# A change to a kernel

A Trainium2 kernel in raw Bass. Each change is traced through the code before it is run; then its result is given, and at the end why.

## The inputs

From the reference program:

~~~python
kernel_name = 'mk_macaron_d1_jaxref_r8_beb9ea'
_drawn_inputs = setup_inputs
def setup_inputs(seed: int=0):
    np.random.seed(seed)
    _w = jnp.asarray
    def _L0_attn_setup():
        import jax, jax.numpy as jnp
        import numpy as np
        D_MODEL = 128
        N_HEAD = 16
        HEAD_DIM = D_MODEL // N_HEAD
        EPS = 1e-06
        B, T = (4, 128)
        def _eml(x, agg, eps=EPS):
            return jnp.log(jnp.abs(x) + eps) - jnp.log(agg + eps)
        def _split_heads(t):
            b, s, _ = t.shape
            return t.reshape(b, s, N_HEAD, HEAD_DIM).transpose(0, 2, 1, 3)
        key = jax.random.key(seed)
        k0, k1, k2, k3 = jax.random.split(key, 4)
        x = jax.random.normal(k0, (B, T, D_MODEL), dtype=jnp.float32)
        bound = 0.1 / np.sqrt(D_MODEL)
        w_qkv = jax.random.uniform(k1, (3 * D_MODEL, D_MODEL), jnp.float32, -bound, bound)
        w_ky = jax.random.uniform(k2, (D_MODEL, D_MODEL), jnp.float32, -bound, bound)
        w_proj = jax.random.uniform(k3, (D_MODEL, D_MODEL), jnp.float32, -bound, bound)
        return {'x': x, 'w_qkv': w_qkv, 'w_ky': w_ky, 'w_proj': w_proj}
    _L0_attn_in = _L0_attn_setup()
    def _L0_ffn_setup():
        import jax, jax.numpy as jnp
        import numpy as np
        S, N, D, F, E = (256, 8, 128, 512, 8)
        STD = 0.02
        key = jax.random.key(seed)
        ks = jax.random.split(key, 5)
        x = jax.random.normal(ks[0], (S, N, D), dtype=jnp.float32)
        Wg = jax.random.normal(ks[1], (E, D), dtype=jnp.float32) * STD
        W1 = jax.random.normal(ks[2], (E, F, D), dtype=jnp.float32) * STD
        b1 = jnp.zeros((E, F), dtype=jnp.float32)
        W2 = jax.random.normal(ks[3], (E, D, F), dtype=jnp.float32) * STD
        b2 = jnp.zeros((E, D), dtype=jnp.float32)
        return {'x': x, 'Wg': Wg, 'W1': W1, 'b1': b1, 'W2': W2, 'b2': b2}
    _L0_ffn_in = _L0_ffn_setup()
    _d = {'L0_attn_x': _L0_attn_in['x'], 'L0_attn_w_qkv': _L0_attn_in['w_qkv'], 'L0_attn_w_ky': _L0_attn_in['w_ky'], 'L0_attn_w_proj': _L0_attn_in['w_proj'], 'L0_ffn_Wg': _L0_ffn_in['Wg'], 'L0_ffn_W1': _L0_ffn_in['W1'], 'L0_ffn_b1': _L0_ffn_in['b1'], 'L0_ffn_W2': _L0_ffn_in['W2'], 'L0_ffn_b2': _L0_ffn_in['b2']}
    _x0 = _d['L0_attn_x']
    _d['L0_attn_x'] = jax.random.normal(jax.random.fold_in(jax.random.key(seed), 1), (4, 512, 128), dtype=_x0.dtype)
    del _x0
    return _d
def setup_inputs(seed=0):
    import zlib
    import numpy as np
    out = dict(_drawn_inputs(seed))
    spreads = {'L0_ffn_b1': (0.0, 0.8), 'L0_ffn_b2': (0.0, 0.457)}
    factors = {'L0_attn_w_qkv': 8.0,
     'L0_attn_w_ky': 8.0,
     'L0_attn_w_proj': 8.0,
     'L0_ffn_Wg': 2.965,
     'L0_ffn_W1': 5.925,
     'L0_ffn_W2': 5.367}
    for name, (base, spread) in spreads.items():
        noise = np.random.default_rng([zlib.crc32(name.encode()), seed]).standard_normal(out[name].shape)
        drawn = base * np.exp(spread * noise) if base else spread * noise
        out[name] = jnp.asarray(drawn.astype(out[name].dtype))
    for name, factor in factors.items():
        out[name] = (out[name] * factor).astype(out[name].dtype)
    return out
~~~

## The kernel

This version passes the check below. Parts that the changes do not touch are left out, as marked.

~~~python
import numpy as np
import concourse.bass as bass
from concourse import mybir
from contextlib import ExitStack
P = 128
NT = 16
NB, TB = 4, 4
SEQ = TB * P
E, F = 8, 512
FC = F // P
W1_W = F + FC
RING = 4
FETCHED, FASTER = 4, 7
NS = NT + E - 1
H, HD = 16, 8
HP = H // 2
TERMS = 3
Q_TERMS = (0, 0, 1, 1, 0, 2, 1, 2)
K_TERMS = (0, 1, 0, 1, 2, 0, 2, 1)
PRODUCTS = len(Q_TERMS)
KROWS = HD * PRODUCTS
# ... lines 22 to 24 left out
SCALE = float(1.0 / np.sqrt(HD))
# ... lines 26 to 28 left out
STEPS = NB * HP
LAG = HP + 4
# ... lines 31 to 39 left out
QUAD = 32
PJ_BANK = 4
SLOTS = (slice(0, 2), slice(2, 4), slice(4, 6))
TWO_SLOTS = LAG
AV_BANK = 6
QV_BANK = 6
WEIGH_TILES = (0, 1, 3, 2)
AO_COL = 256
J_OFF = {0: 0, 3: 512, 1: 640, 2: 1024}
HEAD_W = 1280
STACK_DMAS = 16 * PRODUCTS
A_AT = HP - 1
R_AT = A_AT + 1
Q_AT = R_AT + 1
C_AT = LAG + HP - 1
V_AT = C_AT + 1
N_AT = LAG + HP + 1
T_AT = N_AT + 1
P_AT = T_AT + 1
X_AT = P_AT + 1
END_STEP = (NB - 1) * HP + X_AT + 2
LN_PARTS = ((0, 0, 2), (0, 2, 4), (1, 0, 1), (1, 1, 4), (2, 0, 3), (2, 3, 4))
PROJECTIONS = ((0, 0), (1, 0), (2, 0), (0, 1), (1, 1), (2, 1), (0, 2), (0, 3), (1, 2), (1, 3), (2, 2), (2, 3))
STACKS = ((0, 1), (1, 2), (2, 3), (3, 4), (4, 5), (5, 6), (6, 8), (8, 10), (10, 12))
FIRST_PROJECTIONS = 3
FIRST_ROWS = 2
# ... lines 66 to 71 stand in the diff
TURN_BANK = ((0, 1, 0, 1), (0, 1, 0, 7), (7, 7, 0, 1))
def part_no(r, i):
    return r * len(ROUTE_TILES[0]) + i + 1
def leaving(v):
    return v - 3 if v % 2 == 1 and 0 <= v - 3 < STEPS else None
def fills_before(s):
    return 3 * min(s, STEPS) + 3 * max(0, min(s - LAG, STEPS))
def a_fill(s, g):
    return fills_before(s) + (2 * g + 1 if s >= LAG else g)
def b_fill(v, g):
    return fills_before(v + LAG) + (2 * g if v + LAG < STEPS else g)
FILLS = [(kind, s - (LAG if kind else 0), g) for s in range(STEPS + LAG) for g in range(3)
         for kind in (1, 0) if 0 <= s - (LAG if kind else 0) < STEPS]
# ... lines 85 to 91 stand in the diff
    return 8 * min(s, LAG) + 2 * max(s - LAG, 0)
def directs_before(s):
# ... lines 94 to 106 stand in the diff
    ds = bass.ds
    ctx = ExitStack()
    with ctx:
        def sb(name, shape, dt=f32):
            return ctx.enter_context(nc.sbuf_tensor(name, shape, dt))
        def sem(name):
            return ctx.enter_context(nc.semaphore(name))
        X = sb("X", [P, NT, P])
        R1 = sb("R1", [P, 8192])
        W1 = R1[:, 0:RING * W1_W].rearrange("p (r n) -> p r n", r=RING)
        W2 = R1[:, RING * W1_W:RING * W1_W + E * F]
        XN2 = R1[:, 0:2048].rearrange("p (n d) -> p n d", n=NT)
        XNT2 = R1[:, 2048:4096]
        REM = R1[:, 4096:5120].rearrange("p (r n) -> p r n", r=2)
        WB = R1[:, 0:5120].rearrange("p (r n) -> p r n", r=2)
        QP3 = R1[:, 5120:5888].bitcast(bf16).rearrange("p (t n) -> p t n", t=TERMS)
        AOT = R1[:, 5888:6400]
        AO = R1[:, 6400:6976].rearrange("p (i h c) -> p i h c", i=TB, h=H)
        NUM = R1[:, 6976:7488].rearrange("p (i h c) -> p i h c", i=TB, h=H)
        OT = R1[:, 7488:8000]
        QREM = OT
        stats = R1[:, 8000:8096].rearrange("p (n s) -> p n s", n=NT)
        mv = R1[:, 8096:8128].rearrange("p (n s) -> p n s", n=NT)
# ... lines 130 to 140 left out
        TC = R3[:, 20992:20992 + NT * TERMS * NS // 2].bitcast(bf16)\
# ... lines 142 to 144 left out
        RH = R3[:, 22528:23552].bitcast(bf16).rearrange("p (n r) -> p n r", n=NT)
# ... lines 146 to 148 left out
        HT = R3[:, 8960:9984].rearrange("p (r n) -> p r n", r=2)
# ... lines 150 to 166 left out
        QT = sb("QT", [P, NT, P])
        VF = sb("V", [P, NT * H * (HD + 1) + QUAD])
        V = VF[:, 0:NT * H * (HD + 1)].rearrange("p (n h c) -> p n h c", n=NT, h=H)
# ... lines 170 to 197 left out
        agg = sb("agg", [P, TB, 2, STEPS])
# ... lines 199 to 204 left out
        PS = ctx.enter_context(nc.psum_tensor("PS", [P, 8, 512], f32))
# ... lines 206 to 272 left out
        s_qps = sem("scaled_q_stacked")
# ... lines 274 to 276 left out
        s_mag = sem("magnitudes_of_act_ready")
# ... lines 278 to 282 left out
        s_aot = sem("av_out_of_psum")
        s_aotp = sem("av_transposed")
        s_ao = sem("av_copied")
# ... lines 286 to 320 left out
        def _(sp):
# ... lines 322 to 369 left out
            def scaled_q_stack(b):
                if b == 1:
                    sp.wait_ge(s_stk[6], STACK_DMAS)
                if b >= 2:
                    sp.wait_ge(s_pb, 6 * HP * (b - 1))
                for term, ready in enumerate((s_qhi, s_qmid, s_qlo)):
                    sp.wait_ge(ready, b + 1)
                    for t in rows_of(Q_TERMS, term):
                        sp.dma_start(QPS[stack_rows(t), (b + 1) % 2, :, :], QP3[:, term, :])\
                            .then_inc(s_qps, 16)
# ... lines 380 to 400 left out
            sp.wait_ge(s_pb, 6 * STEPS)
# ... lines 402 to 405 left out
            sp.wait_ge(s_aotp, STEPS // 2)
# ... lines 407 to 416 left out
        def _(pool):
# ... lines 418 to 490 left out
            def fetch_in_slot(r, t):
# ... lines 492 to 494 left out
                elif t < FASTER:
                    pool.wait_ge(s_up, r * NS + t - FETCHED)
                elif k == 0:
                    pool.wait_ge(s_y, r * NS + 3 * n + 1)
                elif k == 1:
                    pool.wait_ge(s_vx, r * NT + 3 * n + 4)
                elif k == 2:
# ... lines 502 to 526 left out
            for m in range(2):
                pool.tensor_copy(WH[:, m, :].rearrange("p (half r q) -> p half r q", half=2, r=2 * HD),
                                 WA[:, WCOL[m], :].rearrange("p (r half q) -> p half r q", half=2, r=2 * HD))\
# ... lines 530 to 547 left out
            def scale_q(b):
# ... lines 549 to 551 left out
                for i in range(TB):
                    q = QT[:, b * TB + i, :].rearrange("p (par d pair) -> p par d pair", par=2, d=HD)
                    r = spread(t4[:, i * H:(i + 1) * H].rearrange(
                        "p (par o pair) -> p par o pair", par=2, o=1), 2, HD)
                    pool.tensor_tensor(q, q, r, ALU.mult).then_inc(s_qsc, 1)
            def query_part(b, part):
                t0, t4, s_, u_, p_, den = (rt[:, j, :] for j in range(6))
                if part == 0:
# ... lines 560 to 564 left out
                link(pool.tensor_scalar(p_, p_, (1.0 / 5.0, 1.0 / 3.0, 1.0)[part - 1], None, ALU.add))
                if part == 3:
                    link(pool.tensor_tensor(p_, p_, s_, ALU.mult))
                    pool.tensor_scalar(ckf(b), p_, 2.0, None, ALU.mult).then_inc(s_ck, 1)
            def value_sums(b):
                if b == 0:
                    for i in (2, 3, 8):
                        pool.wait_ge(s_stk[i], STACK_DMAS)
# ... lines 573 to 575 left out
                of = [V[:, b * TB + i, :, 0:HD] for i in range(3)]
# ... lines 577 to 591 left out
            def scaled_q_terms(b):
                pool.wait_ge(s_qrem, b + 1)
                if b:
                    pool.wait_ge(s_qps, STACK_DMAS * b)
# ... lines 596 to 598 left out
            def normalise(b):
# ... lines 600 to 602 left out
                pool.wait_ge(s_ao, HP * (b + 1))
                if b == NB - 1:
                    pool.tensor_tensor(numf, numf, aof[:, :, 0:HD], ALU.add).then_inc(s_sum, 1)
                    return
                den = rt[:, 5, :]
                pool.tensor_tensor(den, den, aof[:, :, HD], ALU.add).then_inc(s_den, 1)
                link(pool.tensor_tensor(numf, numf, aof[:, :, 0:HD], ALU.add))
                pool.wait_ge(s_drec, b + 1)
                pool.tensor_tensor(numf, numf, spread(den.rearrange("p (n o) -> p n o", o=1), 2, HD),
# ... lines 612 to 621 left out
                    pattern = [[0, 2], [-1, P]]
                pool.affine_select(out=diagonal, in_=diagonal, compare_op=ALU.is_ge, fill=0.0, base=0,
                                   pattern=pattern, channel_multiplier=1).then_inc(s_clip, 1)
            def lower_triangle(v):
                pool.wait_ge(s_ln, 2 * v + 2)
                diagonal = weights(v)[:, :, J_OFF[2]:J_OFF[2] + P]
                pool.affine_select(out=diagonal, in_=diagonal, compare_op=ALU.is_ge, fill=0.0, base=0,
                                   pattern=[[0, 2], [1, P]], channel_multiplier=-1).then_inc(s_low, 1)
            def terms(s):
                m = s - 1 + FIRST_PROJECTIONS
                if s == 1:
                    second_term(2)
                    third_term(2)
                if 0 < s < A_AT:
                    second_term(m)
                    third_term(m)
                elif s == A_AT:
                    second_term(m)
                elif s == R_AT:
                    third_term(m - 1)
                    second_term(m)
                elif s == Q_AT:
                    third_term(m - 1)
# ... lines 645 to 651 stand in the diff
                    if at == (R_AT if b else A_AT):
                        agg_sums(b)
                    if at == R_AT and not LAG <= s < STEPS:
                        scale_q(b)
                    if at == Q_AT + (b in MIDDLE):
                        scaled_q_terms(b)
                    if at == (C_AT - 4 if b else C_AT - 5):
                        value_sums(b)
                    if at == V_AT:
                        key_counts(b)
                    if at == N_AT and s >= STEPS:
                        normalise(b)
                terms(s)
                for b in range(NB):
                    at = s - b * HP
                    if b in MIDDLE:
                        if at in (Q_AT + 2, Q_AT + 3, Q_AT + 4, Q_AT + 6):
                            query_part(b, min(at - Q_AT - 2, QUERY_PARTS - 1))
                    elif at == Q_AT:
                        for part in range(QUERY_PARTS):
                            query_part(b, part)
                if LAG <= s < STEPS:
                    for g in DIRECT:
# ... lines 675 to 682 left out
            pool.wait_ge(s_pa, TB * STEPS)
# ... lines 684 to 688 left out
        def _(act):
# ... lines 690 to 693 left out
            def deviations(part):
                _, b0, b1 = LN_PARTS[part]
                act.wait_ge(s_var, part + 1)
# ... lines 697 to 708 left out
            def gelu(r, s, k):
                act.wait_ge(s_up, s + (r * NS + 1))
                for c in range(FC):
                    if c == 0 and (not isinstance(s, int) or s >= 2):
                        act.wait_ge(s_dn, s + (r * NS - 1))
                    last = act.activation(HT[:, k % 2, c * P:(c + 1) * P],
                                          PS[:, k % 2, c * P:(c + 1) * P], ACT.Gelu,
                                          bias=W1[:, k, F + c:F + c + 1])
                last.then_inc(s_h, 1)
# ... lines 718 to 746 left out
            def first_term(m):
                u, c = m // 2, m % 2
                act.wait_ge(s_pj, m + 1)
                if u == 4:
                    for i in range(2):
                        act.wait_ge(s_stk0[i], STACK_DMAS)
                        act.wait_ge(s_stk[i], STACK_DMAS)
                if u == 5:
                    for i in (2, 3):
                        act.wait_ge(s_stk[i], STACK_DMAS)
# ... lines 757 to 785 left out
            def after(s):
                if s == 0:
                    for t in range(FIRST_ROWS):
                        q_rows(t)
                    first_term(2)
                if s == 2:
                    copy_xnt(1, 3, 4, XNT2)
                if s + FIRST_PROJECTIONS < len(PROJECTIONS):
                    first_term(s + FIRST_PROJECTIONS)
                if FIRST_ROWS <= s < NT // 2:
                    q_rows(s)
                if not LAG <= s < STEPS - 1:
                    late(s)
            def late(s):
                for b in range(NB):
                    if s == b * HP + T_AT:
                        act.wait_ge(s_ot, b + 1)
                        act.wait_ge(s_qlo, min(b + 2, NB))
                        act.activation(OT, PS[:, 7, :], ACT.Copy).then_inc(s_otc, 1)
            def exponentials(s, g):
                act.wait_ge(s_read, dve_reads(a_fill(s, g)))
                for i, at in Y_TILES[g]:
                    for par in range(2):
                        e = CL[g][:, par, at:at + (i + 1) * P]
                        act.activation(e, e, ACT.Exp, scale=SCALE,
                                       accum_out=aggf[:, ds(s + (2 * i + par) * STEPS, 1)])\
# ... lines 812 to 818 stand in the diff
            def direct_exponentials(s, g):
                act.wait_ge(s_pa, 6 * s + 2 * (g + 1))
                if s == LAG:
                    act.wait_ge(s_e, exps_before(LAG))
                else:
                    act.wait_ge(s_asum, directs_before(s - 1) + g)
                act.activation(CL[g][:, :, :], PS[:, SLOTS[slot(a_fill(s, g))], 0:Y_N[g]], ACT.Exp, scale=SCALE)\
                    .then_inc(s_exq, 1)
            def magnitudes(v):
                act.wait_ge(s_pb, 6 * v + 6)
                if v < 3:
                    act.wait_ge(s_read, dve_reads(b_fill(v, 0)))
                else:
                    act.wait_ge(s_av, TB * ((v - 3) // 2) + 4)
                act.activation(weights(v)[:, :, 2 * SEQ:HEAD_W], PS[:, SLOTS[slot(b_fill(v, 2))], 0:SEG_N[2]],
                               ACT.Abs).then_inc(s_mag, 1)
            def scaled_q(b):
                act.wait_ge(s_qt, b + 1)
                act.wait_ge(s_qps, STACK_DMAS * b)
                act.activation(QP3[:, 0, :], PS[:, 7, :], ACT.Copy).then_inc(s_qhi, 1)
            def av_out(v):
                act.wait_ge(s_av, TB * (v // 2 + 1))
                if v == 0:
                    act.wait_ge(s_stk[7], STACK_DMAS)
                else:
                    act.wait_ge(s_aotp, v // 2)
                act.activation(AOT, PS[:, AV_BANK, :], ACT.Copy).then_inc(s_aot, 1)
            for s in range(END_STEP):
                v = s - LAG
                if LAG <= s < STEPS:
                    for b in MIDDLE:
                        if s - b * HP == Q_AT + 1:
                            scaled_q(b)
                    if leaving(v) is not None:
                        av_out(leaving(v))
                    if v:
                        logs(v - 1, 1)
                    logs(v, 0)
                    if s > LAG:
                        late(s - 1)
                    direct_exponentials(s, 1)
                    exponentials(s, 0)
                    magnitudes(v)
                    direct_exponentials(s, 2)
                else:
                    if s > STEPS and leaving(v) is not None:
                        av_out(leaving(v))
                    if 1 <= v <= STEPS:
# ... lines 867 to 872 stand in the diff
                after(s)
                for b in range(2):
                    if s == TURN_AT[b]:
                        copy_xnt(2, b, b + 1, XNT1)
                if s == TURN_AT[2] + 1:
                    copy_xnt(2, 2, 3, XNT1)
                if s == LN_EARLY:
                    deviations(4)
                if s == LN_EARLY + 1:
                    normal_rows(0, 6, 3)
            copy_xnt(2, 3, 4, XNT1)
            deviations(5)
            tables(EXP_AND_LN)
            normal_rows(6, 12, 3)
            normal_rows(12, 16, 4)
            ffn(1)
        @block.vector
        def _(dve):
            done = [0]
            def mark(ins, times=1):
                done[0] += times
                ins.then_inc(s_dve, 1)
            def settle():
# ... lines 896 to 899 left out
            def moments(b):
                for n in range(b * TB, (b + 1) * TB):
                    mark(dve.bn_stats(stats[:, n, :], X[:, n, :]))
                settle()
                for n in range(b * TB, (b + 1) * TB):
                    mark(dve.bn_aggr(mv[:, n, :], stats[:, n, :]))
            def variance(part):
                _, b0, b1 = LN_PARTS[part]
# ... lines 908 to 910 left out
            def inverse(part):
                k, b0, b1 = LN_PARTS[part]
                var, std, inv, tmp = (lnt[:, j, b0 * TB:b1 * TB] for j in range(4))
                dve.wait_ge(s_std, part + 1)
# ... lines 915 to 922 left out
            def deviation(part):
                variance(part)
                inverse(part)
            def normal_rows(part, xn):
                _, b0, b1 = LN_PARTS[part]
# ... lines 928 to 930 left out
            def layer_norm(part, xn):
                deviation(part)
                normal_rows(part, xn)
# ... lines 934 to 941 left out
            def of_part(bank, n0, n1):
                return PS[:, bank, n0 * E:n1 * E].rearrange("p (n e) -> p n e", n=n1 - n0)
            def route_scores(r, i):
                n0, n1 = ROUTE_TILES[r][i]
                n, part = n1 - n0, part_no(r, i)
# ... lines 947 to 951 left out
                dve.wait_ge(s_sc, part)
                link(dve.reduce_max(mx_, scores, axis=AX))
                dve.tensor_tensor(sh_, scores, over_e(mx_), ALU.subtract).then_inc(s_sh, 1)
                dve.wait_ge(s_sh, part)
# ... lines 956 to 961 left out
            def route_ranks(r, i):
# ... lines 963 to 966 left out
                link(dve.tensor_tensor(posm_, of_part(RANK_BANKS[r][i], n0, n1), oh_, ALU.mult))
                link(dve.reduce_sum(posf[:, n0:n1], posm_, axis=AX))
            def slot_map(r):
                count = PS[:, RANK_BANKS[r][-1], NT * E:NT * E + E]
# ... lines 971 to 1046 left out
            def reloaded(b):
                dve.wait_ge(s_xg[b], 16)
                moments(b)
            def loaded(b):
                dve.wait_ge(s_x[b], 16)
                moments(b)
# ... lines 1053 to 1073 left out
            def v_rows(t):
                dve.wait_ge(s_qc, t + 1)
                for k in range(2):
                    dve.tensor_copy(V[:, 2 * t + k, :, 0:HD],
# ... lines 1078 to 1095 left out
            def clip_scores(s, g):
# ... lines 1097 to 1100 left out
                mask = MA[:, Y_MASK[g]:Y_MASK[g] + n].rearrange("p (o n) -> p o n", o=1)
                dve.scalar_tensor_tensor(
                    out=CL[g][:, :, :], in0=PS[:, SLOTS[slot(a_fill(s, g))], 0:n], scalar=-CLIP,
                    in1=spread(mask, 1, 2), op0=ALU.max, op1=ALU.min).then_inc(s_read, 1)
            def abs_scores(v, g):
                n, at = SEG_N[g], 512 * g
                dve.wait_ge(s_pb, 6 * v + 2 * (g + 1))
                if v == 2 and g == 0:
                    for i in (2, 3, 4, 5, 8):
                        dve.wait_ge(s_stk[i], STACK_DMAS)
                elif v >= 3:
                    dve.wait_ge(s_av, TB * ((v - 3) // 2) + (1, 3, 4)[g])
                mask = MB[:, SEG_MASK[g]:SEG_MASK[g] + n].rearrange("p (o n) -> p o n", o=1)
                dve.tensor_tensor(
                    weights(v)[:, :, at:at + n].bitcast(i32),
                    PS[:, SLOTS[slot(b_fill(v, g))], 0:n].bitcast(i32),
                    spread(mask, 1, 2), ALU.bitwise_and).then_inc(s_read, 1)
            def direct_sums(s, g):
                dve.wait_ge(s_clip, directs_before(s) + g)
                for i, at in Y_TILES[g]:
                    last = dve.reduce_sum(agg[:, i, :, s:s + 1].rearrange("p r o -> p (r o)"),
                                          CL[g][:, :, at:at + (i + 1) * P], axis=AX)
                last.then_inc(s_asum, 1)
# ... lines 1124 to 1135 stand in the diff
                dve.wait_ge(s_ck, b + 1)
                if b:
                    dve.wait_ge(s_ot, b)
                dve.tensor_tensor(NUM.rearrange("p i h c -> p (i h) c"),
# ... lines 1140 to 1149 stand in the diff
            def after(s):
                for b in range(NB):
                    at = s - b * HP
                    if at == R_AT:
                        dve.wait_ge(s_apre, b + 1)
                        dve.reciprocal(rt[:, 0:2, :], rt[:, 0:2, :]).then_inc(s_arec, 1)
                    if at == Q_AT and b not in MIDDLE:
                        scaled_q_terms(b)
                m = s - 1 + FIRST_PROJECTIONS
                if s == 1:
                    remainder(2)
                    dve.wait_ge(s_c, 9)
                    for t in range(FIRST_ROWS):
                        v_rows(t)
                if s and m < len(PROJECTIONS):
                    remainder(m)
                if FIRST_ROWS < s <= NT // 2:
                    v_rows(s - 1)
                for b in range(NB):
                    at = s - b * HP
                    if at == V_AT:
                        v_prefix(b)
                    if b == NB - 1 and at == N_AT:
                        dve.wait_ge(s_dpre, 1)
                        dve.wait_ge(s_ao, HP * NB)
                        den = rt[:, 5, :]
                        link(dve.tensor_tensor(den, den, AO.rearrange("p i h c -> p (i h) c")[:, :, HD],
                                               ALU.add))
                        dve.reciprocal(den, den).then_inc(s_drec, 1)
                        numf = NUM.rearrange("p i h c -> p (i h) c")
                        dve.wait_ge(s_sum, 1)
                        dve.wait_ge(s_drec, NB)
# ... lines 1182 to 1187 stand in the diff
                xb = X[:, b * TB:(b + 1) * TB, :]
                dve.tensor_tensor(xb, PS[:, 7, :].rearrange("p (n d) -> p n d", n=TB), xb,
                                  ALU.add).then_inc(s_xr, 1)
                dve.wait_ge(s_xr, b + 1)
            def den_reciprocal(b):
                dve.wait_ge(s_den, b + 1)
                dve.reciprocal(rt[:, 5, :], rt[:, 5, :]).then_inc(s_drec, 1)
            def full_step(s):
                v = s - LAG
                abs_scores(v, 0)
                for b in MIDDLE:
                    if s - b * HP == Q_AT + 1:
                        scaled_q_terms(b)
                if v:
                    direct_sums(s - 1, 1)
                for b in range(NB - 1):
                    if s - b * HP == N_AT + 1:
                        den_reciprocal(b)
                if v and s % HP == 0:
                    direct_sums(s - 1, 2)
                clip_scores(s, 0)
                between(s, 0)
                abs_scores(v, 1)
                if v and s % HP:
                    direct_sums(s - 1, 2)
                between(s, 1)
                if leaving(v) is not None:
                    heads_out(leaving(v))
                after(s)
            def between(s, g):
                for b in range(NB):
# ... lines 1219 to 1229 stand in the diff
                    dve.wait_ge(s_lo, 12)
                if LAG <= s < STEPS:
                    full_step(s)
                    continue
                if s == STEPS:
# ... lines 1235 to 1241 stand in the diff
                    if s < STEPS:
                        clip_scores(s, g)
                    between(s, g)
                after(s)
                if s == LN_EARLY - 1:
                    variance(4)
                if s == LN_EARLY:
                    inverse(4)
                    route_scores(1, 0)
            variance(5)
            route_ranks(1, 0)
            dve.wait_ge(s_std, 6)
            dve.reciprocal(lnt[:, 2, (NB - 1) * TB:], lnt[:, 1, (NB - 1) * TB:]).then_inc(s_linv, 1)
            route_scores(1, 1)
            route_ranks(1, 1)
            ffn(1)
        @block.tensor
        def _(pe):
            def turn(k, g):
                if k == 0:
                    pe.wait_ge(s_x[g], 16)
                if k == 2:
# ... lines 1264 to 1266 left out
                for j in range(TB):
# ... lines 1268 to 1270 left out
                    last = pe.transpose(PS[:, TURN_BANK[k][g], j * P:(j + 1) * P],
                                        (XN2 if k == 1 else X)[:, n, :], ident[:, :])
                last.then_inc(s_tp, 1)
            def gate(r, i, n0, n1):
                for n in range(n0, n1):
                    if n % TB == 0:
                        pe.wait_ge(s_xnt, 2 * NB * r + n // TB + 1)
                    last = pe.matmul(PS[:, SCORE_BANKS[r][i], n * E:(n + 1) * E], XNT1[:, n * P:(n + 1) * P],
                                     WC[:, :], start=True, stop=True)
                if n1 == ROUTE_TILES[r][i][1]:
                    last.then_inc(s_sc, 1)
            def ranks(r, i):
# ... lines 1283 to 1285 left out
                pe.matmul(PS[:, RANK_BANKS[r][i], n0 * E:end * E], utri[:, :], oh[:, n0:end, :],
                          start=True, stop=False)
                for n in range(end - 1):
                    first = max(n + 1, n0)
                    last = pe.matmul(PS[:, RANK_BANKS[r][i], first * E:end * E], onesb[:, :],
                                     spread(oh[:, n:n + 1, :], 1, end - first), start=False,
                                     stop=n == end - 2)
                last.then_inc(s_rk, 1)
            def idle_products(n, bank=6):
                for _ in range(n):
                    pe.matmul(PS[:, bank, :], onesb[:, :],
                              spread(onesb[:, :].rearrange("p (o n) -> p o n", o=1), 1, TB),
                              start=True, stop=True)
            def slot_tokens(r):
                pe.wait_ge(s_ti, r + 1)
                pe.wait_ge(s_tin, r + 1)
                for k, (n0, n1) in enumerate(ROW_PARTS):
                    pe.wait_ge(s_rh, len(ROW_PARTS) * r + k + 1)
                    for n in range(n0, n1):
                        last = pe.matmul(PS[:, INDEX_BANK, 0:2 * NT], RH[:, n, :],
                                         TI[:, n, :, :].rearrange("p k t -> p (k t)"),
                                         start=k == 0 and n == n0, stop=n == NT - 1)
                last.then_inc(s_ix, 1)
            def slot_coefficients(r):
                pe.wait_ge(s_tc, r + 1)
                for n in range(NT):
                    last = pe.matmul(PS[:, COEF_BANK, 0:TERMS * NS], RH[:, n, :], TC[:, n, :, :],
                                     start=n == 0, stop=n == NT - 1)
                last.then_inc(s_cf, 1)
# ... lines 1315 to 1321 left out
            def up(r, s, e):
# ... lines 1323 to 1327 left out
                for c in range(FC):
                    last = pe.matmul(PS[:, s % 2, c * P:(c + 1) * P],
                                     W1[:, s % RING, c * P:(c + 1) * P],
                                     XT[:, ds(e * (-P) + P * s, P)], start=True, stop=True)
                last.then_inc(s_up, 1)
            def down(r, s, e):
# ... lines 1334 to 1336 left out
                for c in range(FC):
                    last = pe.matmul(PS[:, 6 + s % 2, 0:P], HT[:, s % 2, c * P:(c + 1) * P],
                                     W2[:, ds(e * F + c * P, P)], start=c == 0, stop=c == FC - 1)
                last.then_inc(s_dn, 1)
            def ring_uses(k):
                return len(range(k, NS, RING))
            def ffn(r):
                idle_products((10, 12)[r])
                slot_tokens(r)
                idle_products((20, 14)[r])
# ... lines 1347 to 1384 left out
            def q_v_rows(t):
# ... lines 1386 to 1390 left out
                for k in range(2):
                    n = 2 * t + k
                    last = pe.matmul(PS[:, QV_BANK + t % 2, k * 2 * P:(k + 1) * 2 * P],
                                     XNT2[:, n * P:(n + 1) * P], WA[:, 0:2, :], start=True, stop=True)
                last.then_inc(s_qv, 1)
            pe.wait_ge(s_wa, 16)
            idle_products(44, INDEX_BANK)
            turn(1, 0)
            pe.wait_ge(s_xnt, NB + 1)
            pe.wait_ge(s_wh, 2)
            for m in range(2):
                project(m)
            for t in range(FIRST_ROWS):
                q_v_rows(t)
            project(2)
            for b in range(1, NB - 1):
                turn(1, b)
            pe.wait_ge(s_xnt, 2 * NB - 1)
            pe.wait_ge(s_c, 9)
            def slot_free(n):
                if n == 3 * TWO_SLOTS:
                    pe.wait_ge(s_hi, 12)
                    pe.wait_ge(s_rem, 12)
                elif n >= 2:
                    before = n - (2 if n < 3 * TWO_SLOTS else 3)
                    kind, of, g = FILLS[before]
                    if kind == 0 and direct(of, g):
                        pe.wait_ge(s_exq, directs_before(of) + g)
                    elif kind == 1 and by_act(of, g):
# ... lines 1420 to 1427 stand in the diff
                for i, at in Y_TILES[g]:
                    for par in range(2):
                        rows = slice(64 * par, 64 * par + KROWS)
                        last = pe.matmul(PS[:, SLOTS[slot(n)], :][:, par, at:at + (i + 1) * P],
                                         QS[rows, hp, (b * TB + i) * P:(b * TB + i + 1) * P],
                                         YS[rows, hp, b * SEQ:b * SEQ + (i + 1) * P], start=True, stop=True)
                        if (i, at) == Y_TILES[g][-1]:
                            last.then_inc(s_pa, 1)
            def scores_b(v, g):
                b, hp, n = v // HP, v % HP, b_fill(v, g)
                slot_free(n)
                at = 0
                for j in SEG_J[g]:
                    w = SEQ - j * P
                    for par in range(2):
                        rows = slice(64 * par, 64 * par + KROWS)
                        last = pe.matmul(PS[:, SLOTS[slot(n)], :][:, par, at:at + w],
                                         KS[rows, hp, (b * TB + j) * P:(b * TB + j + 1) * P],
                                         QPS[rows, (b + 1) % 2, hp, j * P:SEQ], start=True, stop=True)
                        if j == SEG_J[g][-1]:
                            last.then_inc(s_pb, 1)
                    at += w
# ... lines 1450 to 1460 stand in the diff
                    for par in range(2):
                        quad = QUAD * (2 * par + u % 2)
                        head = ((b * TB + j) * H + par * HP + u % HP) * (HD + 1)
                        last = pe.matmul(PS[quad:quad + QUAD, AV_BANK, j * P:SEQ],
                                         VF[:, head:head + QUAD],
                                         weights(u)[:, par, J_OFF[j]:J_OFF[j] + SEQ - j * P],
                                         start=piece == 0, stop=piece == TB - 1)
# ... lines 1468 to 1479 stand in the diff
                if part == 0:
                    if b + 1 < NB:
                        pe.wait_ge(s_qrem, b + 2)
                    if b:
                        pe.wait_ge(s_xr, b)
                    if b == NB - 1:
                        pe.wait_ge(s_xnt, 2 * NB + 2)
                    pe.matmul(PS[:, 7, :], tri[:, :], V[:, b * TB:(b + 1) * TB, :, 0:HD], start=True, stop=False)
                else:
                    pe.wait_ge(s_vs, b + 1)
                    pe.matmul(PS[:, 7, P:2 * P], ones[:, :], V[:, b * TB:b * TB + 1, :, 0:HD], start=False, stop=False)
                    pe.matmul(PS[:, 7, 2 * P:SEQ], ones[:, :], VS, start=False, stop=True).then_inc(s_cv, 1)
            def after(s):
                if s != 1 and s + FIRST_PROJECTIONS < len(PROJECTIONS):
                    project(s + FIRST_PROJECTIONS)
                if s == 2:
                    pe.wait_ge(s_qc, 2)
                    pe.wait_ge(s_vc, 4)
                    turn(1, NB - 1)
                if FIRST_ROWS <= s < NT // 2:
                    q_v_rows(s)
                if s == NT // 2 + 1:
                    pe.wait_ge(s_qc, NT // 2)
                    pe.wait_ge(s_vc, NT)
                for b in range(NB):
                    at = s - b * HP
                    if at == Q_AT:
# ... lines 1507 to 1509 left out
                        for i in range(TB):
                            last = pe.transpose(PS[:, 7, i * P:(i + 1) * P], QT[:, b * TB + i, :],
                                                ident[:, :])
                        last.then_inc(s_qt, 1)
                if not LAG <= s < STEPS - 1:
                    late(s)
            def late(s):
                for b in range(NB):
                    at = s - b * HP
                    if at == T_AT:
                        pe.wait_ge(s_num, b + 1)
                        for i in range(TB):
                            last = pe.transpose(PS[:, 7, i * P:(i + 1) * P],
                                                NUM[:, i, :, :].rearrange("p h c -> p (h c)"), ident[:, :])
                        last.then_inc(s_ot, 1)
                    if at == P_AT:
                        pe.wait_ge(s_otc, b + 1)
                        for i in range(TB):
                            last = pe.matmul(PS[:, 7, i * P:(i + 1) * P], OT[:, i * P:(i + 1) * P],
                                             WA[:, 4, :], start=True, stop=True)
                        last.then_inc(s_pr, 1)
            for s in range(END_STEP):
                v = s - LAG
                if s == 0:
                    for i in range(2):
                        pe.wait_ge(s_stk0[i], STACK_DMAS)
                if s == HP // 2:
                    for i in range(2):
                        pe.wait_ge(s_stk[i], STACK_DMAS)
                for i, (m0, _) in enumerate(STACKS):
                    which, b = PROJECTIONS[m0]
                    if i >= 2 and (v if which == 2 else s) == b * HP:
                        pe.wait_ge(s_stk[i], STACK_DMAS)
                if 0 <= v < STEPS and v % HP == 0:
                    pe.wait_ge(s_qps, STACK_DMAS * (v // HP + 1))
                for g in range(3):
                    if g == 2 and s == LN_EARLY:
                        idle_products(3, RANK_BANKS[1][0])
                    if LAG <= s < STEPS:
# ... lines 1549 to 1552 left out
                        if g == 0 and s % 2 == 0 and s > LAG:
# ... lines 1554 to 1563 left out
                    else:
                        if g == 2 and leaving(v) is not None:
                            weighed_t(leaving(v))
                        if 0 <= v < STEPS:
                            scores_b(v, g)
                        if g == 0 and leaving(v) is not None:
                            weigh(leaving(v), 2)
                            weigh(leaving(v), 3)
                        if g == 0 and leaving(v + 1) is not None:
                            weigh(leaving(v + 1), 0)
                        if s == 2 and g == 2:
                            project(1 + FIRST_PROJECTIONS)
                        if s < STEPS:
                            scores_a(s, g)
                        if g == 2 and leaving(v + 1) is not None:
                            weigh(leaving(v + 1), 1)
                    if s % HP == C_AT % HP and 0 <= s - C_AT < STEPS:
                        for k in ((0,), (1,), ())[g]:
                            v_prefix((s - C_AT) // HP, k)
                after(s)
                if s == TURN_AT[0]:
                    pe.wait_ge(s_xr, NB - 1)
                    turn(2, 0)
                if s == TURN_AT[1]:
                    pe.wait_ge(s_xnt, 2 * NB + 1)
                    turn(2, 1)
                if s == TURN_AT[2]:
                    slot_free(fills_before(END_STEP) + 1)
# ... lines 1592 to 1597 stand in the diff
                    idle_products(6)
                if s == LN_EARLY + 1:
                    idle_products(3)
                if s == LN_EARLY + 2:
                    ranks(1, 0)
                    gate(1, 1, 8, 12)
            pe.wait_ge(s_ao, STEPS)
            pe.wait_ge(s_aot, STEPS // 2)
            turn(2, 3)
            idle_products(3)
            gate(1, 1, 12, 16)
            idle_products(5)
            ranks(1, 1)
            ffn(1)
def kernel(L0_attn_x, L0_attn_w_qkv, L0_attn_w_ky, L0_attn_w_proj, L0_ffn_Wg, L0_ffn_W1, L0_ffn_b1,
           L0_ffn_W2, L0_ffn_b2):
    import concourse.bacc as bacc
    from concourse.bass_utils import run_bass_kernel_spmd
    def c(a):
        return np.ascontiguousarray(a)
    wq, wk, wv = np.split(np.asarray(L0_attn_w_qkv), 3, axis=0)
    def by_channel(w):
        return np.transpose(np.asarray(w).reshape(HP, 2, HD, P), (1, 2, 0, 3)).reshape(P, P).T
    def by_head(w):
        return np.transpose(np.asarray(w).reshape(HP, 2, HD, P), (1, 0, 2, 3)).reshape(P, P).T
    proj = np.transpose(np.asarray(L0_attn_w_proj).reshape(P, HP, 2, HD), (2, 1, 3, 0)).reshape(P, P)
    wattn = np.stack([by_channel(wq), by_head(wv), by_channel(L0_attn_w_ky), by_channel(wk), proj], 1)
    arrays = {
        "x": c(np.asarray(L0_attn_x).reshape(NT * P, P)),
# ... lines 1627 to 1640 left out
~~~

## The check

Each version is built for the chip and then run in the instruction-level simulator with its race detector on. The run must end, and the outputs must be finite and agree with the reference within bounds. A version can fail by a data race, a semaphore race, a deadlock, NaN or inf, wrong values, a read of memory that it has not written, or a refusal by the build. The simulator fills memory that was never written with NaN and refuses most reads of bytes that still belong to an earlier tile.

## Change 1, to the kernel above

~~~diff
--- before.py
+++ after.py
@@ -66,6 +66,8 @@
 LN_EARLY = (NB - 1) * HP + N_AT
 TURN_AT = ((NB - 1) * HP + Q_AT + 8, (NB - 1) * HP + Q_AT + 9, STEPS + LAG - 1, (NB - 1) * HP + X_AT)
 MIDDLE = (1, 2)
+MOMENTS_AT = (STEPS + 4, STEPS + 6)
+ROUNDED = (1, 2, 3)
 ROUTE_TILES = ((0, 8), (8, 16)), ((0, 8), (8, 16))
 SCORE_BANKS, RANK_BANKS, INDEX_BANK, COEF_BANK = ((2, 3), (3, 2)), ((4, 5), (5, 4)), 2, 3
 ROW_PARTS = ((0, 6), (6, 12), (12, 16))
@@ -85,7 +87,7 @@
 def direct(s, g):
     return s >= LAG and g in DIRECT
 def by_act(v, g):
-    return v + LAG < STEPS and g == 2
+    return g == 2
 def dve_reads(n):
     return sum(not (by_act if kind else direct)(s, g) for kind, s, g in FILLS[:n + 1])
 def exps_before(s):
@@ -94,13 +96,6 @@
     return len(DIRECT) * max(s - LAG, 0)
 def slot(n):
     return n % 2 if n < 3 * TWO_SLOTS else (n + 2) % 3
-def ao_fill(v):
-    return b_fill(v, 2) if v < STEPS else fills_before(v + LAG)
-def ao_shared(v):
-    return v + 3 + LAG >= STEPS
-def ao_bank(v):
-    return 2 * slot(ao_fill(v + 3)) if ao_shared(v) else AV_BANK
-HEADS_IN = {ao_fill(v + 3): v + 2 for v in range(0, STEPS, 2) if ao_shared(v)}
 def build(nc, x_in, wattn_in, wg_in, w1_in, w2_in, b2_in, out):
     f32, bf16, u32, i32 = mybir.dt.float32, mybir.dt.bfloat16, mybir.dt.uint32, mybir.dt.int32
     ALU, ACT, AX = mybir.AluOpType, mybir.ActivationFunctionType, mybir.AxisListType.X
@@ -645,7 +640,7 @@
                     second_term(m)
                     third_term(m)
             for s in range(END_STEP):
-                if 0 < s - LAG <= STEPS - LAG:
+                if 0 < s - LAG <= STEPS:
                     lower_triangle(s - LAG - 1)
                 for b in range(NB):
                     at = s - b * HP
@@ -812,7 +807,7 @@
                             .then_inc(s_e, 1)
             def logs(v, part):
                 act.wait_ge(s_read, dve_reads(b_fill(v, (0, 2)[part])))
-                if part == 1 and by_act(v, 2):
+                if part == 1:
                     act.wait_ge(s_mag, v + 1)
                 w = weights(v)[:, :, (0, SEQ)[part]:(SEQ, HEAD_W)[part]]
                 act.activation(w, w, ACT.Ln, bias=1.0, scale=1.0).then_inc(s_ln, 1)
@@ -867,6 +862,9 @@
                         logs(v - 1, 1)
                     if 0 <= v < STEPS:
                         logs(v, 0)
+                        magnitudes(v)
+                    if s == (NB - 1) * HP + Q_AT:
+                        scaled_q(NB - 1)
                 if s < LAG:
                     for g in range(3):
                         exponentials(s, g)
@@ -1124,12 +1122,11 @@
             def heads_out(v):
                 dve.wait_ge(s_aotp, v // 2 + 1)
                 w = 2 * (HD + 1)
-                bank = ao_bank(v)
                 for par in range(2):
                     at = v % HP * (HD + 1) + par * HP * (HD + 1)
                     dve.tensor_copy(
                         AO.rearrange("p i h c -> p i (h c)")[:, :, at:at + w],
-                        PS[:, bank, AO_COL:AO_COL + TB * 2 * w].rearrange("p (i r) -> p i r", i=TB)
+                        PS[:, AV_BANK, AO_COL:AO_COL + TB * 2 * w].rearrange("p (i r) -> p i r", i=TB)
                         [:, :, par * w:(par + 1) * w]).then_inc(s_ao, 1)
             def v_prefix(b):
                 dve.wait_ge(s_cv, b + 1)
@@ -1140,10 +1137,8 @@
                                   PS[:, 7, :].rearrange("p (h c) -> p h c", c=HD),
                                   over_e(ckf(b), HD), ALU.mult).then_inc(s_vp, 1)
             def scaled_q_terms(b):
-                if b not in MIDDLE:
+                if b not in ROUNDED:
                     dve.wait_ge(s_qt, b + 1)
-                    if b:
-                        dve.wait_ge(s_qps, STACK_DMAS * b)
                     dve.tensor_copy(QP3[:, 0, :], PS[:, 7, :]).then_inc(s_qhi, 1)
                 dve.wait_ge(s_qhi, b + 1)
                 dve.tensor_tensor(QREM, PS[:, 7, :], QP3[:, 0, :], ALU.subtract).then_inc(s_qrem, 1)
@@ -1182,6 +1177,9 @@
                         dve.tensor_tensor(numf, numf, over_e(den, HD), ALU.mult).then_inc(s_num, 1)
                     if b and at == X_AT:
                         residual(b)
+                        if b >= len(MOMENTS_AT):
+                            moments(b)
+                    if b < len(MOMENTS_AT) and s == MOMENTS_AT[b]:
                         moments(b)
             def residual(b):
                 dve.wait_ge(s_pr, b + 1)
@@ -1219,11 +1217,8 @@
                     at = s - b * HP
                     if g == 0 and at == N_AT + 1 and b < NB - 1 and s >= STEPS:
                         den_reciprocal(b)
-                    if b == 0 and at == X_AT + 1:
-                        if g == 0:
-                            residual(b)
-                        if g == 1:
-                            moments(b)
+                    if b == 0 and at == X_AT + 1 and g == 0:
+                        residual(b)
             for s in range(END_STEP):
                 v = s - LAG
                 if v == 1:
@@ -1235,7 +1230,7 @@
                     direct_sums(s - 1, 1)
                     direct_sums(s - 1, 2)
                 for g in range(3):
-                    if 0 <= v < STEPS:
+                    if 0 <= v < STEPS and not by_act(v, g):
                         abs_scores(v, g)
                     if g == 2 and leaving(v) is not None:
                         heads_out(leaving(v))
@@ -1420,8 +1415,6 @@
                         pe.wait_ge(s_mag, of + 1)
                     else:
                         pe.wait_ge(s_read, dve_reads(before))
-                    if n - 3 in HEADS_IN:
-                        pe.wait_ge(s_ao, HEADS_IN[n - 3])
             def scores_a(s, g):
                 b, hp, n = s // HP, s % HP, a_fill(s, g)
                 slot_free(n)
@@ -1450,11 +1443,9 @@
             def weigh(v, piece):
                 j = WEIGH_TILES[piece]
                 pe.wait_ge(s_ln, 2 * v + (3 if piece == 0 else 4))
-                if j == 2 and by_act(v, 2):
+                if j == 2:
                     pe.wait_ge(s_low, v + 2)
-                if piece == 0 and v and ao_shared(v - 2):
-                    pe.wait_ge(s_aot, v // 2)
-                elif piece == 0 and v:
+                if piece == 0 and v:
                     pe.wait_ge(s_ao, v)
                 b = v // HP
                 for u in (v, v + 1):
@@ -1468,12 +1459,10 @@
                 last.then_inc(s_av, 1)
             def weighed_t(v):
                 pe.wait_ge(s_aot, v // 2 + 1)
-                if ao_shared(v):
-                    slot_free(ao_fill(v + 3))
                 used = ident[:, :].rearrange("p (q r) -> p q r", r=QUAD)[:, :, 0:HD + 1]
                 for i in range(TB):
                     at = AO_COL + i * 4 * (HD + 1)
-                    last = pe.matmul(PS[:, ao_bank(v), at:at + 4 * (HD + 1)],
+                    last = pe.matmul(PS[:, AV_BANK, at:at + 4 * (HD + 1)],
                                      AOT[:, i * P:(i + 1) * P], used, start=True, stop=True)
                 last.then_inc(s_aotp, 1)
             def v_prefix(b, part):
@@ -1592,6 +1581,7 @@
                     turn(2, 2)
                 if s == LN_EARLY - 1:
                     pe.wait_ge(s_read, dve_reads(fills_before(END_STEP) - 1))
+                    pe.wait_ge(s_mag, STEPS)
                     gate(1, 0, 0, 2)
                 if s == LN_EARLY:
                     gate(1, 0, 2, 8)
~~~

### Trace

1. The hunks, in order.
 - Constants: adds `MOMENTS_AT` and `ROUNDED`.
 - `by_act(v, g)` becomes `g == 2` for every v, so `dve_reads` counts fewer fills.
 - `ao_fill`, `ao_shared`, `ao_bank` and `HEADS_IN` go.
 - Pool: `lower_triangle` runs for all 32 heads steps (`s_low`).
 - ACT `logs`: part 1 always waits `s_mag`.
 - ACT tail: adds `magnitudes(v)` and `scaled_q(NB - 1)` (bank 7, QP3, `s_qhi`).
 - DVE `heads_out`: always reads `AV_BANK`, which is 6.
 - DVE `scaled_q_terms`: only b=0 copies to QP3; its `s_qps` wait goes.
 - DVE `after` and `between`: the moments of batches 0 and 1 move.
 - DVE tail: skips `abs_scores(v, 2)`.
 - PE `slot_free`: drops the `s_ao` wait.
 - PE `weigh`: `s_low` wait for every j == 2, `s_ao` wait in place of `s_aot`.
 - PE `weighed_t`: writes bank 6, no `slot_free`.
 - PE at `LN_EARLY - 1`: adds a wait on `s_mag`.

2. Constants: HP=8, STEPS=32, LAG=12, A_AT=7, R_AT=8, Q_AT=9, C_AT=19, V_AT=20, N_AT=21, T_AT=22, P_AT=23, X_AT=24, END_STEP=24+26=50, LN_EARLY=45, TURN_AT=(41,42,43,48).

3. Does every head get one `s_low` and one `s_mag`? Pool runs `lower_triangle(s - 13)` for s=13..44, heads 0..31. `magnitudes(v)` runs at s=12..31 in the steady branch and s=32..43 in the tail, v=0..31. `s_mag` reaches 32, so `pe.wait_ge(s_mag, STEPS)` at s=44 can be met. `weigh(30, 3)` asks `s_low` 32, met after Pool's step 44. Closed.

4. Can the tail deadlock? Take s=33, v=21. PE g=0: `scores_b(21,0)`, `weigh(18,2)`, `weigh(18,3)`, which need `s_ln` 40, that is `logs(19,1)`, from ACT step 32. ACT step 33: `av_out(18)` needs `s_av` 40, met by PE g=0; then logs(20,1), logs(21,0), then `magnitudes(21)`, which needs `s_pb` 132 (PE g=2) and `s_av` 4*9+4=40. PE g=2 first does `weighed_t(18)`, which needs `s_aot` 10, given by `av_out(18)`. `scores_b(21,2)` needs fill n-3, head 20's g=2, released by `s_mag` 21 in ACT step 32. No cycle.

5. Do the read counts match? The DVE skips exactly `by_act` fills, and `slot_free` sends such fills to `s_mag`. `logs(v,1)` reads columns 512:1280: DVE wrote 512:1024 and ACT 1024:1280, covered by `s_read` and `s_mag`. The overwrite of old weights waits `s_av` ...+4, the same bound as in the steady part, and covers the pair two heads back. Closed.

6. `scaled_q(3)` at s=33: it waits `s_qt` 4 and `s_qps` for three batches, then reads bank 7. DVE waits `s_qhi` 4 before its own read of bank 7, so ACT and DVE reads of that bank are ordered. The removed `s_qps` wait in DVE served b=3, and ACT now carries it before `s_qhi`. Closed.

7. Moments: `residual(0)` happens at s=25, `moments(0)` at 36; `residual(1)` at 32, `moments(1)` at 38; `moments(2)` at 40. `variance(4)` covers batches 0 to 2 at s=44. Stats are separate slices per n. Closed.

8. Bank 6 within the pairs. `weighed_t(v)` writes columns 256:544-32=512 at most: AO_COL + 4*4*9*... per i 36 columns, 256..400. It waits `s_aot`, so ACT's read of AV_BANK is over. `heads_out(v)` waits `s_aotp`. The next pair's `weigh(v+2, 0)` waits `s_ao >= v+2`, the number after `heads_out(v)` (two increments a pair). For v=18: `weigh(20,0)` waits 20. Pair against pair is ordered.

9. Who else writes bank 6? `def idle_products(n, bank=6)` does: full-bank matmuls with `start=True`. Its tail calls: `idle_products(3, RANK_BANKS[1][0])` goes to bank 5. The call after `gate(1, 0, 2, 8)`, under `if s == LN_EARLY:` (hunk lines 1592 to 1597 end with that gate, and the printed `idle_products(6)` follows at the same depth), passes n=6 and leaves bank=6. `idle_products(3)` at s=46 does likewise.

10. Which pair is live at s=45? v=33, odd, `leaving(33)` = 30. PE at g=0 does weigh(30,2) and weigh(30,3); at g=2 `weighed_t(30)`, now into bank 6, giving `s_aotp` 16. Then `after(45)`: no projections, no T_AT (46) or P_AT (47), no v_prefix. Then `gate(1,0,2,8)`: bank 3, its only wait `s_xnt` >= 10, for n=4, given by ACT's copy at step 42. Then six matmuls writing all 512 columns of bank 6.

11. Does anything hold these six until `heads_out(30)` has read? DVE waits `s_aotp` 16 and does two `tensor_copy` from bank 6, columns 256 on, raising `s_ao` to 32. PE's first wait for that is `pe.wait_ge(s_ao, STEPS)`, after the step loop. The PE waits between `weighed_t(30)` and the idle products name only `s_xnt`. No `weigh` for a pair 32 exists that would carry an `s_ao` wait. In the old code this pair's result sat in a slot bank, and bank 6's last reader was `av_out(30)`, ordered by the `s_aot` wait in `weighed_t`. That protection no longer covers the reader.

12. The effect: a TensorE write and a VectorE read of one bank in all quadrants with no order. The Trainium skill's PSUM page says two engines on one bank and quadrant at once collide with an error, with no arbitration; the products would also replace the values still to be copied. PE has only six short gate matmuls before the writes.

13. Weighing: the steps on counts, deadlock, scaled_q and moments close. The unordered pair is `idle_products(6)` on bank 6 against `heads_out(30)` in step 45, present on every schedule and met by the race detector before any output comparison. The forecast is a data race; wrong values would be only its later sign.

Verdict before the run: it fails with a data race (chance of passing: 5 in 100).

### Result

The version failed with a data race.

~~~text
PsumBankConflict: PSUM bank conflict (core 0): DVE READ(PS) and the earlier PE WRITE(PS) both use PSUM bank 6, partitions 0-31, and nothing orders them: the earlier instruction is PE instruction #1321 and engine DVE is only synchronized with PE instructions through #1309.
Prior Instruction I-7678 :  PE Matmult out=[dt.float32@PS_set+3072:[[4096, 128], [1, 512]]] in=[dt.bfloat16@onesb_set:[[128, 128], [0, 4], [1, 128]], dt.bfloat16@onesb_set:[[128, 128], [1, 128]]] start_tensor_calc=True stop_tensor_calc=True tile_size=(128, 128) tile_position=(0, 0) 
Current Instruction I-4037 : DVE TensorCopy wait:S[av_transposed]>=16 out=[dt.float32@R1_set+6454:[[8192, 128], [144, 4], [1, 18]]] in=[dt.float32@PS_set+3328:[[4096, 128], [36, 4], [1, 18]]]  update:S[av_copied]++1
  Fil
~~~

## Trying a fix

Steps 9 to 11 found this. DVE's wait for `av_transposed` 16 marks `heads_out(30)`, and PE #1321 fits the sixth product, 1309+6+6, if waits are uncounted. The message's tail is cut. `idle_products(3)` repeats the slip. Bank 5, already idled in, frees both without another wait.

~~~diff
--- before.py
+++ after.py
@@ -1586,7 +1586,7 @@
                 if s == LN_EARLY:
                     gate(1, 0, 2, 8)
-                    idle_products(6)
+                    idle_products(6, RANK_BANKS[1][0])
                 if s == LN_EARLY + 1:
-                    idle_products(3)
+                    idle_products(3, RANK_BANKS[1][0])
                 if s == LN_EARLY + 2:
                     ranks(1, 0)
~~~

Bank 6 then gets no product between `weighed_t(30)` and `pe.wait_ge(s_ao, STEPS)`. Bank 5 held fill 189, whose DVE read is counted by the `s_read` wait at step 44, and its next use, `ranks(1, 0)`, follows in PE's queue at step 47. No count or wait changes, so no new deadlock arises. A fault hidden behind this one, in a left-out line or the moved moments, is the remaining risk. Chance of passing: 88 in 100.

The patched version passed the check.

The pass confirms that moving the products cures the fault in the simulator; the patched version was not run on a chip. No order is added and the change stays whole.

The try's "repeats the slip" is false: at step 46 `late` waits `s_num` 4, raised after DVE's wait for `s_ao` 32. That line of the patch was not needed for order. In the forecast, bank 5's "next use" is instead the idle products of step 45.

## Why change 1 failed

The Trainium skill's PSUM page gives the rule: two engines on one bank and quadrant must be ordered. Before the change `ao_bank(30)` was a slot bank, and bank 6's last reader, `av_out(30)`, was covered by the `s_aot` wait in `weighed_t`.

On a chip the page describes a collision error and wrong reads, and the products can overwrite columns not yet copied. How often the timing overlaps was not run.

The trace in hindsight. The trace's forecast was right, by the real cause. Steps 9 to 11 decided it.



Step 11 is false in "PE's first wait for that is `pe.wait_ge(s_ao, STEPS)`": the `s_num` wait of step 46 comes earlier and implies it. The race in step 45 is unaffected.

Step 5 is false for even v in "the pair two heads back". The wait `TB * ((v - 3) // 2) + 4` then covers heads v - 4 and v - 3. The close of that step is unaffected.

The pass of the patched version agrees with the closed doubts on deadlock, counts and moments in the simulator.

To carry over. When a result moves to another PSUM bank, list the accesses by other engines to that bank in the quadrants it shares, including filler matmuls with a default bank argument. For each that comes after the result's last read, find what orders it after that read, directly or through another semaphore and queue order, or move it to a free bank. Look especially at the last pair, where no next `weigh` brings a wait.
